# A change to a kernel

A Trainium2 kernel in raw Bass. Each change is traced through the code before it is run; then its result is given, and at the end why.

## The inputs

From the reference program:

~~~python
kernel_name = 'mk_lm_tower_d1_tok_ids256_r4_ae6283'
~~~

The reference program's inputs, by name, type and shape:

~~~text
x: int32 [2, 2048]
L0_tok_shared_embedding: float32 [12504, 64]
L0_tok_hash_weights_table: float32 [25000, 2]
L0_attn_Q: float32 [8, 64, 64]
L0_attn_E: float32 [8, 64, 64]
L0_ffn_ln1_w: float32 [64]
L0_ffn_ln2_w: float32 [64]
L0_ffn_wq: float32 [64, 64]
L0_ffn_wk: float32 [32, 64]
L0_ffn_wv: float32 [32, 64]
L0_ffn_wo: float32 [64, 64]
L0_ffn_router_w: float32 [8, 64]
L0_ffn_w1: float32 [8, 170, 64]
L0_ffn_w2: float32 [8, 64, 170]
L0_ffn_w3: float32 [8, 170, 64]
~~~

## The kernel

This version passes the check below. Parts that the changes do not touch are left out, as marked.

~~~python
from contextlib import ExitStack
import concourse.bass as bass
from concourse import mybir
F32 = mybir.dt.float32
BF16 = mybir.dt.bfloat16
I32 = mybir.dt.int32
U32 = mybir.dt.uint32
ALU = mybir.AluOpType
ACT = mybir.ActivationFunctionType
AX = mybir.AxisListType.X
P = 128
C = 64
NB, T = 2, 2048
BLK = 512
TPB = BLK // P
NBLK = NB * T // BLK
BPS = T // BLK
NT = NB * T // P
LH = 8
NPAIR = LH // 2
NH, NKV, HD = 4, 2, 16
VW = 32
NQK = (NH + NKV) * HD
# ... lines 24 to 26 left out
QPART = [0, 0, 1, 1, 0, 2]
# ... lines 28 to 31 left out
NKT = (NHID + P - 1) // P
HASHP, HASHM, IC, NSPECIAL, VOCAB = 100003, 12500, 4, 4, 25000
HASH_A, HASH_B = (12345, 20011), (6789, 54321)
EPS_LN, EPS_RMS = 1e-5, 1e-6
# ... lines 36 to 41 stand in the diff
    with ExitStack() as ctx:
        def sb(name, shape, dt=F32):
            return ctx.enter_context(nc.sbuf_tensor(name, shape, dt))
        sems = []
        def sem(name, first=1):
            s = ctx.enter_context(nc.semaphore(name))
            if first:
                sems.append(s)
            return s
        ps = ctx.enter_context(nc.psum_tensor("ps", [P, 8, 512], F32))
        bank = [ps[:, i, :] for i in range(8)]
        parts_dram = nc.dram_tensor("qk_parts", (NBLK, NQK, 3, BLK), BF16, kind="Internal").ap()
        ident = sb("ident", [P, P])
        identb = sb("identb", [P, P], BF16)
        keep_t_ge_u = sb("keep_t_ge_u", [P, P])
        h_all = sb("h_all", [P, NT, C])
        x_all = sb("x_all", [P, NT, C])
        Qs = sb("Qs", [KROWS, NBLK, NH, BLK], BF16)
        Ks = sb("Ks", [KROWS, NBLK, NKV, BLK], BF16)
# ... lines 61 to 76 stand in the diff
        AB = sb("AB", [P, 2, BLK], BF16)
        rTe = sb("rTe", [P, BLK])
        rTo = sb("rTo", [P, BLK])
        qh = sb("qh", [P, NPAIR, BLK])
        om = sb("om", [P, 2, NPAIR, P])
        Gs = sb("Gs", [P, NPAIR, BLK])
        oT = sb("oT", [P, 2 * P])
        Cd = sb("Cd", [P, TPB, P])
        keep = sb("keep", [P, NBLK])
# ... lines 86 to 92 stand in the diff
        def weight3(name, n):
            return sb(name, [P, 3, n], BF16)
        lq3 = weight3("lq3", NPAIR * P)
        wqk3 = weight3("wqk3", 2 * NQK)
        wv3 = weight3("wv3", NKV * HD)
# ... lines 98 to 101 left out
        leS = sb("leS", [P, NPAIR, C])
# ... lines 103 to 105 left out
        neg_t_lt_s = sb("neg_t_lt_s", [P, P], BF16)
        neg_s_gt_t = sb("neg_s_gt_t", [P, P], BF16)
        mxc = sb("mxc", [P, NH, TPB, BPS])
        mneg = sb("mneg", [P, 2, NH * TPB])
# ... lines 110 to 116 stand in the diff
        var2 = sb("var2", [P, NT])
        lg = sb("lg", [P, NT, NE])
        pr = sb("pr", [P, NT, NE])
        tk = sb("tk", [P, NT, NE])
        tr = sb("tr", [P, NT, NE])
        cols = sb("cols", [P, 4, NT])
        rank = sb("rank", [P, NE])
# ... lines 124 to 142 stand in the diff
        om_ps, om_ok = sem("om_ps"), sem("om_ok")
        g_ps, g_ok = sem("g_ps"), sem("g_ok")
        inter_done = sem("inter_done")
        oT_ps, oT_ok = sem("oT_ps"), sem("oT_ok")
        on_ps, on_ok = sem("on_ps"), sem("on_ok")
        qk_ps, v_ps, rope_ok, v_ok = sem("qk_ps"), sem("v_ps"), sem("rope_ok"), sem("v_ok")
        cs_in = sem("cs_in")
        p1_ok, parts_ok = sem("p1_ok"), sem("parts_ok")
        parts_out, qk_in = sem("parts_out"), sem("qk_in")
        out_done = sem("out_done")
        qs_free = sem("qs_free")
        mx_ps, mx_ok, m3_ok, mt_ps, mrow_ok, m_in = sem("mx_ps"), sem("mx_ok"), sem("m3_ok"), sem("mt_ps"), sem("mrow_ok"), sem("m_in")
        st_ps, exp_ok, pv_ok = sem("st_ps"), sem("exp_ok"), sem("pv_ok")
        yT_ps, yT_ok, yn_ps, yn_ok = sem("yT_ps"), sem("yT_ok"), sem("yn_ps"), sem("yn_ok")
        xb_ok, xb1_ok, sb_ok, stb, abb_ok = sem("xb_ok"), sem("xb1_ok"), sem("sb_ok"), sem("stb"), sem("abb_ok")
        wo_ps, wo_ok = sem("wo_ps"), sem("wo_ok")
        var2_ok, sd2_ok = sem("var2_ok"), sem("sd2_ok")
        lg_ps, lg_ok, lm_ok, pe_ok, w_ok = sem("lg_ps"), sem("lg_ok"), sem("lm_ok"), sem("pe_ok"), sem("w_ok")
        WT_ps, WT_ok = sem("WT_ps"), sem("WT_ok")
        gu_ps, wb_ps, sg_ok, hu_ok, hh_ok, w2_done = sem("gu_ps"), sem("wb_ps"), sem("sg_ok"), sem("hu_ok"), sem("hh_ok"), sem("w2_done")
        eT_ok, en_ps, fin_ok = sem("eT_ok"), sem("en_ps"), sem("fin_ok")
        block = ctx.enter_context(nc.Block())
# ... lines 165 to 170 stand in the diff
        S_BEFORE = [sum(STEPS[:k]) for k in range(BPS + 1)]
        NM, NS = M_BEFORE[-1], S_BEFORE[-1]
        def m_after(k, s):
            return 0 if k + 1 == BPS else min(len(M_UNITS[k + 1]), len(M_UNITS[k + 1]) * (s + 1) // (STEPS[k] - 2))
        @block.sync
        def _(sp):
            for s in sems:
                sp.sem_inc(s, 1)
            sp.dma_start(xid[:, :], ids).then_inc(consts_in, 16)
            sp.dma_start(leS[:, :, :], le).then_inc(consts_in, 16)
            sp.dma_start(ln1b[:, :], ln1.to_broadcast([P, C])).then_inc(consts_in, 16)
# ... lines 182 to 193 stand in the diff
                sp.dma_start(parts_dram[bass.ts(n, 1), :, :, :].rearrange("a p s t -> (a p) s t"), qkp[:, :, :]).then_inc(parts_out, 16)
                sp.wait_ge(parts_out, at(n, 16, 16))
                for g in range(NTERM):
                    src = parts_dram[bass.ts(n, 1), 0:NH * HD, QPART[g], :].rearrange("a (h d) t -> d (a h) t", d=HD)
                    sp.dma_start(Qs[g * HD:(g + 1) * HD, bass.ts(n, 1), :, :].rearrange("p a h t -> p (a h) t"), src).then_inc(qk_in, 16)
# ... lines 199 to 204 stand in the diff
                    for g in range(3):
                        sp.dma_start(Qs[KSC + g:KSC + g + 1, b * BPS + k, :, :].rearrange("p h (i t) -> p (h i) t", t=P),
                                     mrow[g * NH * TPB:(g + 1) * NH * TPB, :]).then_inc(m_in, 16)
            with sp.Fori(0, NBLK) as n:
                sp.wait_ge(fin_ok, at(n))
                sp.dma_start(outv[:, bass.ts(n, TPB), :], fin[:, :, :]).then_inc(out_done, 16)
            sp.wait_ge(out_done, at(NBLK - 1, 16, 16))
        @block.gpsimd
        def _(pool):
# ... lines 214 to 225 left out
            for e in range(NE):
                nc.gpsimd.memset(rank[:, e:e + 1], float(NE - e))
            pool.drain()
            nc.gpsimd.affine_select(out=neg_t_lt_s[:, :], in_=neg_t_lt_s[:, :], compare_op=ALU.is_ge, fill=NEG,
                                    base=0, pattern=[[-1, P]], channel_multiplier=1)
            nc.gpsimd.affine_select(out=neg_s_gt_t[:, :], in_=neg_s_gt_t[:, :], compare_op=ALU.is_ge, fill=NEG,
                                    base=0, pattern=[[1, P]], channel_multiplier=-1)
            for g in range(NKV):
                nc.gpsimd.memset(Vn[:, :, g * VW + HD:g * VW + HD + 1], 1.0)
# ... lines 235 to 289 stand in the diff
                    act.wait_ge(m_in, at(b, 48 * k, 48 * BPS))
                    a.activation(mrow[:, :], bank[6].bitcast(BF16)[0:3 * NH * TPB, 0:P], ACT.Copy).then_inc(mrow_ok, 1)
                mrow_copy(0)
                for k in range(BPS):
                    for s in range(STEPS[k]):
                        i = S_BEFORE[k] + s
                        off = max(0, s - TPB * k) * P
                        for hp in range(2):
# ... lines 298 to 300 left out
                            a.activation(pexp[:, i % 2, 2 * hp:2 * hp + 2, off:], ps[:, 2 * hp:2 * hp + 2, off:], ACT.Exp,
                                         scale=float(HD) ** -0.5).then_inc(exp_ok, 1)
# ... lines 303 to 306 left out
                    a.activation(yT[:, :], bank[7], ACT.Copy).then_inc(yT_ok, 1)
            with act.Fori(0, NBLK) as n:
# ... lines 309 to 311 left out
                a.activation(Sx[:, :, 2 * C:3 * C], y_all[:, bass.ts(n, TPB), :], ACT.Copy).then_inc(xb1_ok, 1)
                act.wait_ge(stb, at(n))
                act.wait_ge(wo_ps, at(n, 0))
                a.activation(AB[:, :, :], bank[0].bitcast(BF16).rearrange("p (s t) -> p s t", s=2), ACT.Copy).then_inc(abb_ok, 1)
            act.wait_ge(var2_ok, at(0))
            a.activation(var2[:, :], var2[:, :], ACT.Sqrt).then_inc(sd2_ok, 1)
            with act.Fori(0, NBLK) as n:
                act.wait_ge(stb, at(n, NBLK))
                act.wait_ge(xb_ok, at(n))
                a.activation(Sx[:, :, 0:C], hn[:, :, :], ACT.Copy)
                a.activation(Sx[:, :, 2 * C:3 * C], hn[:, :, :], ACT.Copy).then_inc(xb1_ok, 1)
                act.wait_ge(stb, at(n, NBLK + 1))
                act.wait_ge(stb, 1)
                a.activation(ABf[:, bass.ts(n, 1), :, :].rearrange("p a s t -> p (a s) t"),
                             bank[0].bitcast(BF16).rearrange("p (s t) -> p s t", s=2), ACT.Copy).then_inc(abb_ok, 1)
            act.wait_ge(lm_ok, at(0))
            a.activation(pr[:, :, :], lg[:, :, :], ACT.Exp).then_inc(pe_ok, 1)
            with act.Fori(0, NBLK) as n:
                act.wait_ge(WT_ps, at(n))
                act.wait_ge(wb_ps, at(n, 0, NKT))
                a.activation(WT[:, :], bank[7].bitcast(BF16)[0:3 * EW, 0:BLK], ACT.Copy).then_inc(WT_ok, 1)
# ... lines 333 to 338 left out
                a.activation(yT[:, :], bank[6], ACT.Copy).then_inc(eT_ok, 1)
        @block.vector
        def _(dve):
# ... lines 342 to 345 left out
            v.memset(Cd[:, :, :], 0.0)
            v.memset(keep[:, :], 1.0)
            dve.drain()
            for s in range(1, NB + 1):
                v.memset(keep[:, s * BPS - 1:s * BPS], 0.0)
            dve.wait_ge(consts_in, at(0, 96, 16))
            v.tensor_scalar(dig[:, 0, :], xid[:, :], 63, None, ALU.bitwise_and)
            v.tensor_scalar(dig[:, 1, :], xid[:, :], 6, 63, ALU.logical_shift_right, ALU.bitwise_and)
# ... lines 354 to 395 stand in the diff
                v.tensor_tensor(wres[:, 0:n], wtmp[:, 0:n], dst[:, 0, :], ALU.subtract).then_inc(weight_free, 1)
                v.tensor_copy(dst[C:P, 2, :], dst[C:P, 0, :])
                dve.drain()
                v.tensor_copy(dst[:, 1, :], wres[:, 0:n])
# ... lines 400 to 495 stand in the diff
                        i, h, c = M_UNITS[k][u]
                        r = M_BEFORE[k] + u
                        w = BLK if c < k else (i + 1) * P
                        dve.wait_ge(mx_ps, at(b, r + 1, NM))
                        v.tensor_reduce(mxc[:, h, i, c:c + 1], bank[4 + r % 2][:, 0:w], AX, ALU.max).then_inc(mx_ok, 1)
                    if last == len(M_UNITS[k]) and last > first:
# ... lines 502 to 514 left out
                        v.tensor_tensor(m3[:, 2, :], mneg[:, 1, :], m3[:, 1, :], ALU.subtract).then_inc(m3_ok, 1)
                        dve.drain()
                maxima(0, 0, len(M_UNITS[0]))
                for k in range(BPS):
# ... lines 519 to 528 left out
                    v.tensor_tensor(y_all[:, bass.ds(b * (T // P) + k * TPB, TPB), :].rearrange("p t (h d) -> p t h d", h=NH),
                                    yn[:, :, :, 0:HD], bcast(rden[:, :, :], HD), ALU.mult).then_inc(yn_ok, 1)
                    dve.drain()
            def split_rest_b(x):
# ... lines 533 to 536 left out
                v.tensor_tensor(Sx[:, :, 3 * C:4 * C], res[:, :, :], Sx[:, :, C:2 * C], ALU.subtract).then_inc(sb_ok, 1)
# ... lines 538 to 607 left out
            v.tensor_tensor(w3s[:, :, 2, 0:NE], tk[:, :, :], w3s[:, :, 1, 0:NE], ALU.subtract).then_inc(w_ok, 1)
            with dve.Fori(0, NBLK) as n:
                for j in range(NKT):
                    m = min(P, NHID - j * P)
                    dve.wait_ge(sg_ok, at(n, j + 1, NKT))
                    v.tensor_tensor(hu[0:m, j % 2, :], sg[0:m, j % 2, :], bank[2 + j % 2][0:m, :], ALU.mult).then_inc(hu_ok, 1)
# ... lines 614 to 616 left out
                    v.tensor_tensor(hh[0:m, j % 2, :], hu[0:m, j % 2, :], bank[4 + j % 2][0:m, :], ALU.mult).then_inc(hh_ok, 1)
# ... lines 618 to 621 left out
                v.tensor_tensor(sq[:, :, :], xc[:, :, :], en[:, :, 1, :], ALU.add)
                dve.drain()
                dve.wait_ge(out_done, at(n, 0, 16))
                v.tensor_tensor(fin[:, :, :], sq[:, :, :], h_all[:, bass.ts(n, TPB), :], ALU.add).then_inc(fin_ok, 1)
                dve.drain()
        @block.tensor
# ... lines 628 to 703 stand in the diff
                    if first == 0:
                        pe.wait_ge(qk_in, at(b, 12 * 16 * (k + 1), 12 * 16 * BPS))
                    for u in range(first, last):
                        i, h, c = M_UNITS[k][u]
                        r = M_BEFORE[k] + u
                        w = BLK if c < k else (i + 1) * P
                        pe.wait_ge(mx_ok, at(b, r - 1, NM) if r >= 2 else at(b, 0, NM))
                        dst = bank[4 + r % 2]
# ... lines 712 to 769 left out
            def stack_transposes_b(n, r):
                pe.wait_ge(sb_ok, at(n, r + 1))
                pe.wait_ge(abb_ok, at(n, r))
                dst = bank[0].bitcast(BF16).rearrange("p (s t) -> p s t", s=2)
                for t in range(TPB):
                    for s in range(2):
# ... lines 776 to 781 stand in the diff
                pe.wait_ge(wo_ok, at(n, 0))
                for t in range(TPB):
                    for i in range(3):
                        last = mm(bank[1][:, t * C:(t + 1) * C], AB[:, i // 2, t * P:(t + 1) * P], wo3[:, i, :], start=(i == 0), stop=(i == 2))
                last.then_inc(wo_ps, 1)
            pe.wait_ge(wo_ok, at(NBLK - 1))
            with pe.Fori(0, NBLK) as n:
                stack_transposes_b(n, NBLK)
                pe.wait_ge(abb_ok, at(n, NBLK + 1))
# ... lines 791 to 797 left out
            with pe.Fori(0, NBLK) as n:
# ... lines 799 to 804 left out
                def down(j):
# ... lines 806 to 810 left out
                    mm(bank[6][s:s + C, :], w2S[0:m, j, :], hh[0:m, j % 2, :], start=(j < 2), stop=(j >= NKT - 2)).then_inc(w2_done, 1)
                for j in range(NKT):
# ... lines 813 to 820 left out
                    mm(bank[4 + j % 2][0:m, :], selb[:, j * P:j * P + m], WT[:, :], start=True, stop=True).then_inc(wb_ps, 1)
# ... lines 822 to 876 left out
~~~

## The check

Each version is built for the chip and then run in the instruction-level simulator with its race detector on. The run must end, and the outputs must be finite and agree with the reference within bounds. A version can fail by a data race, a semaphore race, a deadlock, NaN or inf, wrong values, a read of memory that it has not written, or a refusal by the build. The simulator fills memory that was never written with NaN and refuses most reads of bytes that still belong to an earlier tile.

## Change 1, to the kernel above

~~~diff
--- before.py
+++ after.py
@@ -36,6 +36,9 @@
 NEG = -1e30
 def at(n, k=1, per=1):
     return per * n + k + 1
+def wait(eng, s, value):
+    if not (isinstance(value, int) and value < 2):
+        eng.wait_ge(s, value)
 def bcast(ap, n):
     return ap.unsqueeze(len(ap.shape)).to_broadcast([*ap.shape, n])
 def program(nc, ids, table, hash_w, lq, le, ln1, ln2, wqk, wrot, wv, wo, wr, w1, w3, w2, sel, cos, sin, out):
@@ -61,16 +64,18 @@
         Vn = sb("Vn", [P, NT, NKV * VW])
         xid = sb("xid", [P, NT], I32)
         dig = sb("dig", [P, 3, NT], I32)
-        hsh = sb("hsh", [P, NT])
-        quo = sb("quo", [P, NT], I32)
-        quf = sb("quf", [P, NT])
+        hsh = sb("hsh", [P, 2, NT])
+        quo = sb("quo", [P, 2, NT], I32)
+        quf = sb("quf", [P, 2, NT])
         rows = sb("rows", [P, NT, 3], U32)
         emb = sb("emb", [P, TPB, 2, C])
         embw = sb("embw", [P, TPB, 2])
         t2 = sb("t2", [P, TPB, 2, C])
         xc = sb("xc", [P, TPB, C])
         sq = sb("sq", [P, TPB, C])
-        st = sb("st", [P, 4, TPB])
+        st = sb("st", [P, 5, TPB])
+        rn = sb("rn", [P, TPB, C])
+        xp = t2[:, :, 0, :]
         rr = sb("rr", [P, TPB, 2 * C])
         res = sb("res", [P, TPB, C])
         Sx = sb("Sx", [P, TPB, 4 * C], BF16)
@@ -86,7 +91,7 @@
         hn = sb("hn", [P, TPB, C])
         ln1b = sb("ln1b", [P, C])
         csb = sb("csb", [NQK, 2, BLK])
-        rp = sb("rp", [NQK, 3, BLK])
+        rp = sb("rp", [NQK, 4, BLK])
         qkp = sb("qkp", [NQK, 3, BLK], BF16)
         wtmp = sb("wtmp", [P, NHID])
         wres = sb("wres", [P, NHID])
@@ -110,7 +115,7 @@
         m3 = sb("m3", [P, 3, NH * TPB], BF16)
         mrow = sb("mrow", [3 * NH * TPB, P], BF16)
         pexp = sb("pexp", [P, 2, NH, BLK])
-        yT = sb("yT", [P, BLK])
+        yT = rTe
         rden = sb("rden", [P, TPB, NH])
         y_all = sb("y_all", [P, NT, C])
         ABf = pexp[:, :, :, :].bitcast(BF16).rearrange("p a h (s t) -> p (a h) s t", s=2)
@@ -124,19 +129,20 @@
         w3s = sb("w3s", [P, NT, 3, EW], BF16)
         WT = sb("WT", [3 * EW, BLK], BF16)
         sg, hu, hh = qh[:, 0:2, :], qh[:, 2:4, :], Gs[:, 0:2, :]
-        fin = sb("fin", [P, TPB, C])
+        fin = rn
         consts_in = sem("consts_in")
         weight_in = sem("weight_in")
         weight_free = sem("weight_free")
         dve_w = sem("dve_w")
         masks_ok = sem("masks_ok")
-        init_ok = sem("init_ok")
+        init_ok, late_ok = sem("init_ok"), sem("late_ok")
         rows_ok = sem("rows_ok")
         gathered = sem("gathered", first=0)
         emb_used = sem("emb_used")
-        var_r, sd_r = sem("var_r"), sem("sd_r")
-        xr_ok, x1_ok, split_ok = sem("xr_ok"), sem("x1_ok"), sem("split_ok")
-        stacked, ab_ok = sem("stacked"), sem("ab_ok")
+        var_r = [sem(f"var_r{i}") for i in range(3)]
+        xr_ok, x1_ok, split_ok, stacked, ab_ok = ([sem(f"{x}{i}") for i in range(2)] for x in ("xr_ok", "x1_ok", "split_ok", "stacked", "ab_ok"))
+        sd_r = [sem(f"sd_r{i}") for i in range(3)]
+        rr_ok, sum_ok = sem("rr_ok"), sem("sum_ok")
         rT_ps, rT_ok = sem("rT_ps"), sem("rT_ok")
         cup_ps, cup_ok = sem("cup_ps"), sem("cup_ok")
         qh_ps, qh_ok = sem("qh_ps"), sem("qh_ok")
@@ -165,6 +171,7 @@
         outv = out.rearrange("b (t p) c -> p (b t) c", p=P)
         WEIGHTS = [(lq, lq3, NPAIR * P), (wqk, wqk3[:, :, 0:NQK], NQK), (wrot, wqk3[:, :, NQK:], NQK), (wv, wv3, NKV * HD),
                    (wo, wo3, C), (wr, wr3, NE), (w1, w13, NHID), (w3, w33, NHID)]
+        WEIGHTS_A = 4
         M_UNITS = [[(i, h, c) for i in range(TPB) for h in range(NH) for c in range(k + 1)] for k in range(BPS)]
         M_BEFORE = [sum(len(u) for u in M_UNITS[:k]) for k in range(BPS + 1)]
         STEPS = [TPB * (k + 1) for k in range(BPS)]
@@ -182,12 +189,14 @@
             sp.dma_start(ln2b[:, :], ln2.to_broadcast([P, C])).then_inc(consts_in, 16)
             sp.dma_start(w2S[:, :, :], w2).then_inc(consts_in, 16)
             sp.dma_start(selb[:, :], sel).then_inc(consts_in, 16)
-            for i, (src, _, n) in enumerate(WEIGHTS):
-                if i:
-                    sp.wait_ge(weight_free, at(i - 1))
-                sp.dma_start(wtmp[:, 0:n], src).then_inc(weight_in, 16)
+            def load_weights(first, last):
+                for i in range(first, last):
+                    src, _, n = WEIGHTS[i]
+                    wait(sp, weight_free, at(i - 1))
+                    sp.dma_start(wtmp[:, 0:n], src).then_inc(weight_in, 16)
+            load_weights(0, WEIGHTS_A)
             with sp.Fori(0, NBLK) as n:
-                sp.wait_ge(rope_ok, at(n, 0))
+                sp.wait_ge(rope_ok, at(n, 0, 2))
                 sp.dma_start(csb[:, 0, :], cos[:, bass.ts(n, BLK)]).then_inc(cs_in, 16)
                 sp.dma_start(csb[:, 1, :], sin[:, bass.ts(n, BLK)]).then_inc(cs_in, 16)
                 sp.wait_ge(parts_ok, at(n))
@@ -199,6 +208,7 @@
                     src = parts_dram[bass.ts(n, 1), NH * HD:NQK, KPART[g], :].rearrange("a (h d) t -> d (a h) t", d=HD)
                     sp.dma_start(Ks[g * HD:(g + 1) * HD, bass.ts(n, 1), :, :].rearrange("p a h t -> p (a h) t"), src).then_inc(qk_in, 16)
             sp.wait_ge(qk_in, at(NBLK - 1, 12 * 16, 12 * 16))
+            load_weights(WEIGHTS_A, len(WEIGHTS))
             for b in range(NB):
                 for k in range(BPS):
                     sp.wait_ge(mrow_ok, at(b, k + 1, BPS))
@@ -235,55 +245,122 @@
             pool.drain()
             nc.gpsimd.tensor_copy(identb[:, :], ident[:, :]).then_inc(masks_ok, 1)
             pool.wait_ge(rows_ok, at(0))
-            for n in range(NBLK):
-                if n:
-                    pool.wait_ge(emb_used, at(n, 0))
+            g = nc.gpsimd
+            def gather(n):
+                wait(pool, emb_used, at(n, 0))
                 for t in range(TPB):
                     for h in range(2):
                         pool.indirect_dma_start(emb[:, t, h, :], None, table,
                                                 bass.IndirectOffsetOnAxis(ap=rows[:, n * TPB + t, h:h + 1], axis=0)).then_inc(gathered, 16)
                     pool.indirect_dma_start(embw[:, t, :], None, hash_w,
                                             bass.IndirectOffsetOnAxis(ap=rows[:, n * TPB + t, 2:3], axis=0)).then_inc(gathered, 16)
+            def rotated(n):
+                pool.wait_ge(rope_ok, at(n, 2, 2))
+                g.tensor_tensor(rp[:, 0, :], rp[:, 1, :], rp[:, 2, :], ALU.add).then_inc(sum_ok, 1)
+                pool.wait_ge(p1_ok, at(n))
+                g.tensor_tensor(rp[:, 3, :], rp[:, 0, :], qkp[:, 0, :], ALU.subtract)
+                pool.drain()
+                g.tensor_copy(qkp[:, 1, :], rp[:, 3, :])
+                pool.drain()
+                g.tensor_tensor(qkp[:, 2, :], rp[:, 3, :], qkp[:, 1, :], ALU.subtract).then_inc(parts_ok, 1)
+            gather(0)
+            gather(1)
+            for n in range(NBLK):
+                if n + 2 < NBLK:
+                    gather(n + 2)
+                rotated(n)
+            for i, (_, dst, n) in enumerate(WEIGHTS):
+                if i < WEIGHTS_A:
+                    continue
+                pool.wait_ge(weight_in, at(0, 16 * (i + 1), 16))
+                g.tensor_copy(dst[:, 0, :], wtmp[:, 0:n])
+                pool.drain()
+                g.tensor_tensor(wres[:, 0:n], wtmp[:, 0:n], dst[:, 0, :], ALU.subtract).then_inc(weight_free, 1)
+                pool.drain()
+                g.tensor_copy(dst[:, 1, :], wres[:, 0:n])
+                pool.drain()
+                g.tensor_tensor(dst[0:C, 2, :], wres[0:C, 0:n], dst[0:C, 1, :], ALU.subtract)
+                g.tensor_copy(dst[C:P, 2, :], dst[C:P, 0, :]).then_inc(late_ok, 1)
+                pool.drain()
         @block.scalar
         def _(act):
             a = nc.scalar
             def split_copies(n, i, src):
-                act.wait_ge(xr_ok, at(n, i, 2))
-                act.wait_ge(stacked, at(n, i - 1, 2))
+                act.wait_ge(xr_ok[i], at(n))
+                if i == 0:
+                    wait(act, stacked[0], at(n - 1))
+                    wait(act, stacked[1], at(n - 2))
+                else:
+                    if isinstance(n, int) and n == NBLK - 1:
+                        act.wait_ge(stacked[1], at(n - 1))
+                    else:
+                        act.wait_ge(stacked[0], at(n + 1))
                 a.activation(Sx[:, :, 0:C], src, ACT.Copy)
-                a.activation(Sx[:, :, 2 * C:3 * C], src, ACT.Copy).then_inc(x1_ok, 1)
-            def sqrt(n, i, k):
-                act.wait_ge(var_r, at(n, i, 3))
-                a.activation(st[:, k, :], st[:, k, :], ACT.Sqrt).then_inc(sd_r, 1)
+                a.activation(Sx[:, :, 2 * C:3 * C], src, ACT.Copy).then_inc(x1_ok[i], 1)
+            def sqrt(n, i):
+                act.wait_ge(var_r[i], at(n))
+                a.activation(st[:, 2 + i, :], st[:, 2 + i, :], ACT.Sqrt).then_inc(sd_r[i], 1)
             def evac_ab(n, i):
-                act.wait_ge(stacked, at(n, i, 2))
-                act.wait_ge(*((v_ps, at(n, 0)) if i == 1 else (qh_ps, at(n, NPAIR, NPAIR))))
-                a.activation(AB[:, :, :], bank[0].bitcast(BF16).rearrange("p (s t) -> p s t", s=2),
-                             ACT.Copy).then_inc(ab_ok, 1)
-            with act.Fori(0, NBLK) as n:
-                sqrt(n, 1, 2)
-                split_copies(n, 1, rr[:, :, 0:C])
-                evac_ab(n, 1)
+                act.wait_ge(stacked[i], at(n))
+                if i == 0:
+                    wait(act, v_ps, at(n - 2))
+                elif not (isinstance(n, int) and n == NBLK - 1):
+                    act.wait_ge(qh_ps, at(n + 1, NPAIR, NPAIR))
+                else:
+                    act.wait_ge(v_ps, at(n - 1))
+                a.activation(AB[:, :, :], bank[0].bitcast(BF16).rearrange("p (s t) -> p s t", s=2), ACT.Copy).then_inc(ab_ok[i], 1)
+            def g_copy(n, c):
+                act.wait_ge(g_ps, at(n, c + 1, TPB))
+                a.activation(Gs[:, :, c * P:(c + 1) * P], bank[6 + c % 2].rearrange("p (a t) -> p a t", a=NPAIR),
+                             ACT.Copy).then_inc(g_ok, 1)
+            def v_copy(n):
+                act.wait_ge(v_ps, at(n))
+                act.wait_ge(v_ps, 1)
+                a.activation(Vn[:, bass.ts(n, TPB), :].rearrange("p t (g w) -> p t g w", g=NKV)[:, :, :, 0:HD],
+                             bank[1][:, 0:TPB * NKV * HD].rearrange("p (t g d) -> p t g d", t=TPB, g=NKV),
+                             ACT.Copy).then_inc(v_ok, 1)
+            def first_part(n):
+                act.wait_ge(sum_ok, at(n))
+                act.wait_ge(parts_out, at(n, 0, 16))
+                a.activation(qkp[:, 0, :], rp[:, 0, :], ACT.Copy).then_inc(p1_ok, 1)
+            def main(n, post, prep):
+                evac_ab(n, 0)
                 for p in range(NPAIR):
                     act.wait_ge(qh_ps, at(n, p + 1, NPAIR))
                     a.activation(qh[:, p, :], bank[2 + p % 2], ACT.Copy).then_inc(qh_ok, 1)
-                for c in range(TPB):
-                    act.wait_ge(g_ps, at(n, c + 1, TPB))
-                    a.activation(Gs[:, :, c * P:(c + 1) * P], bank[6 + c % 2].rearrange("p (a t) -> p a t", a=NPAIR),
-                                 ACT.Copy).then_inc(g_ok, 1)
+                if post:
+                    sqrt(n - 1, 1)
+                g_copy(n, 0)
+                if post:
+                    sqrt(n - 1, 2)
+                g_copy(n, 1)
+                if post:
+                    split_copies(n - 1, 1, hn[:, :, :])
+                g_copy(n, 2)
+                if post:
+                    evac_ab(n - 1, 1)
+                g_copy(n, 3)
+                if prep:
+                    sqrt(n + 1, 0)
+                if prep:
+                    split_copies(n + 1, 0, rn[:, :, :])
                 act.wait_ge(oT_ps, at(n))
-                a.activation(oT[:, :], bank[2][:, 0:2 * P], ACT.Copy).then_inc(oT_ok, 1)
-                sqrt(n, 2, 2)
-                sqrt(n, 3, 3)
-                split_copies(n, 2, hn[:, :, :])
-                evac_ab(n, 2)
-                act.wait_ge(v_ps, at(n))
-                a.activation(Vn[:, bass.ts(n, TPB), :].rearrange("p t (g w) -> p t g w", g=NKV)[:, :, :, 0:HD],
-                             bank[1][:, 0:TPB * NKV * HD].rearrange("p (t g d) -> p t g d", t=TPB, g=NKV),
-                             ACT.Copy).then_inc(v_ok, 1)
-                act.wait_ge(rope_ok, at(n))
-                act.wait_ge(parts_out, at(n, 0, 16))
-                a.activation(qkp[:, 0, :], rp[:, 0, :], ACT.Copy).then_inc(p1_ok, 1)
+                a.activation(oT[:, :], bank[4][:, 0:2 * P], ACT.Copy).then_inc(oT_ok, 1)
+                if post:
+                    v_copy(n - 1)
+                    first_part(n - 1)
+            sqrt(0, 0)
+            split_copies(0, 0, rn[:, :, :])
+            main(0, False, True)
+            with act.Fori(1, NBLK - 1) as n:
+                main(n, True, True)
+            main(NBLK - 1, True, False)
+            sqrt(NBLK - 1, 1)
+            sqrt(NBLK - 1, 2)
+            split_copies(NBLK - 1, 1, hn[:, :, :])
+            evac_ab(NBLK - 1, 1)
+            v_copy(NBLK - 1)
+            first_part(NBLK - 1)
             for b in range(NB):
                 def mrow_copy(k):
                     act.wait_ge(mt_ps, at(b, k + 1, BPS))
@@ -354,42 +431,42 @@
             v.tensor_scalar(dig[:, 2, :], xid[:, :], 12, None, ALU.logical_shift_right)
             dve.drain()
             def reduce_mod(m):
-                v.tensor_scalar(quo[:, :], hsh[:, :], 1.0 / m, None, ALU.mult)
-                dve.drain()
-                v.tensor_copy(quf[:, :], quo[:, :])
-                dve.drain()
-                v.scalar_tensor_tensor(hsh[:, :], quf[:, :], -float(m), hsh[:, :], ALU.mult, ALU.add)
-                dve.drain()
-                v.tensor_scalar(quf[:, :], hsh[:, :], 0.0, float(m), ALU.is_lt, ALU.mult)
-                dve.drain()
-                v.tensor_tensor(hsh[:, :], hsh[:, :], quf[:, :], ALU.add)
-                dve.drain()
-                v.tensor_scalar(quf[:, :], hsh[:, :], float(m), -float(m), ALU.is_ge, ALU.mult)
-                dve.drain()
-                v.tensor_tensor(hsh[:, :], hsh[:, :], quf[:, :], ALU.add)
-                dve.drain()
+                v.tensor_scalar(quo[:, :, :], hsh[:, :, :], 1.0 / m, None, ALU.mult)
+                dve.drain()
+                v.tensor_copy(quf[:, :, :], quo[:, :, :])
+                dve.drain()
+                v.scalar_tensor_tensor(hsh[:, :, :], quf[:, :, :], -float(m), hsh[:, :, :], ALU.mult, ALU.add)
+                dve.drain()
+                v.tensor_scalar(quf[:, :, :], hsh[:, :, :], 0.0, float(m), ALU.is_lt, ALU.mult)
+                dve.drain()
+                v.tensor_tensor(hsh[:, :, :], hsh[:, :, :], quf[:, :, :], ALU.add)
+                dve.drain()
+                v.tensor_scalar(quf[:, :, :], hsh[:, :, :], float(m), -float(m), ALU.is_ge, ALU.mult)
+                dve.drain()
+                v.tensor_tensor(hsh[:, :, :], hsh[:, :, :], quf[:, :, :], ALU.add)
+                dve.drain()
+            c = [[float(a * 64 ** k % HASHP) for k in range(3)] for a in HASH_A]
             for i in range(2):
-                c = [float(HASH_A[i] * 64 ** k % HASHP) for k in range(3)]
-                v.tensor_scalar(hsh[:, :], dig[:, 2, :], c[2], float(HASH_B[i]), ALU.mult, ALU.add)
-                dve.drain()
-                v.scalar_tensor_tensor(hsh[:, :], dig[:, 1, :], c[1], hsh[:, :], ALU.mult, ALU.add)
-                dve.drain()
-                v.scalar_tensor_tensor(hsh[:, :], dig[:, 0, :], c[0], hsh[:, :], ALU.mult, ALU.add)
-                dve.drain()
-                reduce_mod(HASHP)
-                reduce_mod(HASHM)
-                v.tensor_scalar(hsh[:, :], hsh[:, :], float(IC), None, ALU.add)
-                dve.drain()
-                v.tensor_tensor(quf[:, :], xid[:, :], hsh[:, :], ALU.subtract)
-                dve.drain()
-                v.scalar_tensor_tensor(quf[:, :], xid[:, :], float(NSPECIAL), quf[:, :], ALU.is_lt, ALU.mult)
-                dve.drain()
-                v.tensor_tensor(rows[:, :, i], hsh[:, :], quf[:, :], ALU.add)
-                dve.drain()
+                v.tensor_scalar(hsh[:, i, :], dig[:, 2, :], c[i][2], float(HASH_B[i]), ALU.mult, ALU.add)
+            dve.drain()
+            for k in (1, 0):
+                for i in range(2):
+                    v.scalar_tensor_tensor(hsh[:, i, :], dig[:, k, :], c[i][k], hsh[:, i, :], ALU.mult, ALU.add)
+                dve.drain()
+            reduce_mod(HASHP)
+            reduce_mod(HASHM)
+            x2 = xid[:, :].unsqueeze(1).to_broadcast([P, 2, NT])
+            v.tensor_scalar(hsh[:, :, :], hsh[:, :, :], float(IC), None, ALU.add)
+            dve.drain()
+            v.tensor_tensor(quf[:, :, :], x2, hsh[:, :, :], ALU.subtract)
+            dve.drain()
+            v.scalar_tensor_tensor(quf[:, :, :], x2, float(NSPECIAL), quf[:, :, :], ALU.is_lt, ALU.mult)
+            dve.drain()
+            v.tensor_tensor(rows[:, :, 0:2].rearrange("p t i -> p i t"), hsh[:, :, :], quf[:, :, :], ALU.add)
             v.tensor_scalar(rows[:, :, 2], xid[:, :], float(VOCAB - 1), None, ALU.min)
             dve.drain()
-            v.tensor_copy(quf[:, :], quf[:, :]).then_inc(rows_ok, 1)
-            for i, (_, dst, n) in enumerate(WEIGHTS):
+            v.tensor_copy(quf[:, :, :], quf[:, :, :]).then_inc(rows_ok, 1)
+            for i, (_, dst, n) in enumerate(WEIGHTS[:WEIGHTS_A]):
                 dve.wait_ge(weight_in, at(0, 16 * (i + 1), 16))
                 v.tensor_copy(dst[:, 0, :], wtmp[:, 0:n])
                 dve.drain()
@@ -400,96 +477,131 @@
                 dve.drain()
                 v.tensor_tensor(dst[0:C, 2, :], wres[0:C, 0:n], dst[0:C, 1, :], ALU.subtract)
                 dve.drain()
-            v.tensor_copy(quf[:, :], quf[:, :]).then_inc(init_ok, 1)
+            v.tensor_copy(quf[:, :, :], quf[:, :, :]).then_inc(init_ok, 1)
             dve.wait_ge(masks_ok, at(0))
-            def inv_norm(n, i, k, x, eps):
+            def mean_square(n, i, x, eps):
                 v.tensor_tensor(sq[:, :, :], x, x, ALU.mult)
                 dve.drain()
                 v.tensor_reduce(st[:, 1, :], sq[:, :, :], AX, ALU.add)
                 dve.drain()
-                v.tensor_scalar(st[:, k, :], st[:, 1, :], 1.0 / C, eps, ALU.mult, ALU.add).then_inc(var_r, 1)
-                dve.wait_ge(sd_r, at(n, i, 3))
-                v.reciprocal(st[:, k, :], st[:, k, :])
-                dve.drain()
-            def center(x):
+                v.tensor_scalar(st[:, 2 + i, :], st[:, 1, :], 1.0 / C, eps, ALU.mult, ALU.add).then_inc(var_r[i], 1)
+            def inverse(n, i):
+                dve.wait_ge(sd_r[i], at(n))
+                v.reciprocal(st[:, 2 + i, :], st[:, 2 + i, :])
+                dve.drain()
+            def center(dst, x):
                 v.tensor_reduce(st[:, 0, :], x, AX, ALU.add)
                 dve.drain()
                 v.tensor_scalar(st[:, 0, :], st[:, 0, :], -1.0 / C, None, ALU.mult)
                 dve.drain()
-                v.tensor_tensor(xc[:, :, :], x, bcast(st[:, 0, :], C), ALU.add)
+                v.tensor_tensor(dst, x, bcast(st[:, 0, :], C), ALU.add)
                 dve.drain()
             def split_rest(n, i, x):
-                dve.wait_ge(x1_ok, at(n, i, 2))
+                dve.wait_ge(x1_ok[i], at(n))
                 v.tensor_tensor(res[:, :, :], x, Sx[:, :, 0:C], ALU.subtract)
                 dve.drain()
                 v.tensor_copy(Sx[:, :, C:2 * C], res[:, :, :])
                 dve.drain()
-                v.tensor_tensor(Sx[:, :, 3 * C:4 * C], res[:, :, :], Sx[:, :, C:2 * C], ALU.subtract).then_inc(split_ok, 1)
-            with dve.Fori(0, NBLK) as n:
-                h0 = h_all[:, bass.ts(n, TPB), :]
+                v.tensor_tensor(Sx[:, :, 3 * C:4 * C], res[:, :, :], Sx[:, :, C:2 * C], ALU.subtract).then_inc(split_ok[i], 1)
+                dve.drain()
+            def block_of(x, n):
+                return x[:, bass.ds(n * TPB, TPB), :]
+            def prep_embed(n):
+                h0 = block_of(h_all, n)
                 dve.wait_ge(gathered, 16 * 3 * TPB * (n + 1))
                 v.tensor_tensor(t2[:, :, :, :], emb[:, :, :, :], bcast(embw[:, :, :], C), ALU.mult).then_inc(emb_used, 1)
                 dve.drain()
                 v.tensor_tensor(h0, t2[:, :, 0, :], t2[:, :, 1, :], ALU.add)
                 dve.drain()
-                center(h0)
-                inv_norm(n, 1, 2, xc[:, :, :], EPS_LN)
-                dve.wait_ge(g_ps, at(n, 0, TPB))
-                v.tensor_tensor(rr[:, :, 0:C], xc[:, :, :], bcast(st[:, 2, :], C), ALU.mult).then_inc(xr_ok, 1)
-                v.tensor_tensor(rr[:, :, C:2 * C], xc[:, :, :], bcast(st[:, 2, :], C), ALU.mult)
-                dve.drain()
-                split_rest(n, 1, rr[:, :, 0:C])
+                center(xp, h0)
+                mean_square(n, 0, xp, EPS_LN)
+            def prep_norm(n):
+                inverse(n, 0)
+                v.tensor_tensor(rn[:, :, :], xp, bcast(st[:, 2, :], C), ALU.mult).then_inc(xr_ok[0], 1)
+                dve.drain()
+                split_rest(n, 0, rn[:, :, :])
+            def post_add(n):
+                h = block_of(h_all, n).rearrange("p (s m) d -> p m s d", s=2)
+                dve.wait_ge(on_ps, at(n))
+                v.tensor_tensor(h, h, bank[5][:, 0:2 * P].rearrange("p (m s d) -> p m s d", m=2, s=2), ALU.add).then_inc(on_ok, 1)
+                dve.drain()
+            def post_center(n):
+                center(xc[:, :, :], block_of(h_all, n))
+                mean_square(n, 1, xc[:, :, :], EPS_LN)
+            def post_norm(n):
+                inverse(n, 1)
+                v.tensor_tensor(block_of(x_all, n), xc[:, :, :], bcast(st[:, 3, :], C), ALU.mult)
+                dve.drain()
+                mean_square(n, 2, block_of(x_all, n), EPS_RMS)
+            def post_split(n):
+                inverse(n, 2)
+                v.tensor_tensor(xc[:, :, :], block_of(x_all, n), bcast(st[:, 4, :], C), ALU.mult)
+                dve.drain()
+                v.tensor_tensor(hn[:, :, :], xc[:, :, :], ln1b[:, :].unsqueeze(1).to_broadcast([P, TPB, C]), ALU.mult).then_inc(xr_ok[1], 1)
+                dve.drain()
+                split_rest(n, 1, hn[:, :, :])
+            def post_rotate(n):
+                dve.wait_ge(qk_ps, at(n))
+                dve.wait_ge(cs_in, at(n, 32, 32))
+                wait(dve, sum_ok, at(n, 0))
+                v.tensor_tensor(rp[:, 1, :], bank[2][0:NQK, :], csb[:, 0, :], ALU.mult).then_inc(rope_ok, 1)
+                v.tensor_tensor(rp[:, 2, :], bank[3][0:NQK, :], csb[:, 1, :], ALU.mult).then_inc(rope_ok, 1)
+            def omega_mask(n, c):
+                for e in range(2):
+                    dve.wait_ge(om_ps, at(n, 2 * c + e + 1, 2 * TPB))
+                    wait(dve, g_ps, at(n, c, TPB))
+                    v.tensor_tensor(om[:, e, :, :], bank[4 + e].rearrange("p (a t) -> p a t", a=NPAIR),
+                                    keep_t_ge_u[:, :].unsqueeze(1).to_broadcast([P, NPAIR, P]), ALU.mult).then_inc(om_ok, 1)
+            def double_r(n):
+                wait(dve, g_ps, at(n, 0, TPB))
+                v.tensor_copy(rr[:, :, 0:C], rn[:, :, :]).then_inc(rr_ok, 1)
+                v.tensor_copy(rr[:, :, C:2 * C], rn[:, :, :]).then_inc(rr_ok, 1)
+            def main(n, post, prep):
                 dve.wait_ge(rT_ps, at(n))
                 v.tensor_copy(rTe[0:C, :], bank[1][0:C, :])
                 v.tensor_copy(rTo[C:P, :], bank[1][C:P, :]).then_inc(rT_ok, 1)
+                if prep:
+                    prep_embed(n + 1)
                 dve.wait_ge(cup_ps, at(n))
                 for c in range(TPB - 1):
                     for s in (slice(0, C), slice(C, P)):
                         last = v.tensor_tensor(Cd[s, c + 1, s], Cd[s, c, s], bank[1][s, c * C:(c + 1) * C], ALU.add)
                     dve.drain()
                 last.then_inc(cup_ok, 1)
-                for c in range(TPB):
-                    for e in range(2):
-                        dve.wait_ge(om_ps, at(n, 2 * c + e + 1, 2 * TPB))
-                        if c:
-                            dve.wait_ge(g_ps, at(n, c, TPB))
-                        v.tensor_tensor(om[:, e, :, :], bank[4 + e].rearrange("p (a t) -> p a t", a=NPAIR),
-                                        keep_t_ge_u[:, :].unsqueeze(1).to_broadcast([P, NPAIR, P]), ALU.mult).then_inc(om_ok, 1)
-                    if c == 0:
-                        dve.wait_ge(inter_done, at(n, 1, TPB))
-                        for s in (slice(0, C), slice(C, P)):
-                            v.tensor_tensor(Cd[s, 0, s], Cd[s, 3, s], bank[1][s, 3 * C:4 * C], ALU.add)
-                        dve.drain()
-                        for s in (slice(0, C), slice(C, P)):
-                            last = v.tensor_scalar(Cd[s, 0, s], Cd[s, 0, s], keep[s, bass.ts(n, 1)], None, ALU.mult)
-                        last.then_inc(cup_ok, 1)
-                dve.wait_ge(on_ps, at(n))
-                v.tensor_tensor(h0.rearrange("p (s m) d -> p m s d", s=2), h0.rearrange("p (s m) d -> p m s d", s=2),
-                                bank[3][:, 0:2 * P].rearrange("p (m s d) -> p m s d", m=2, s=2), ALU.add).then_inc(on_ok, 1)
-                dve.drain()
-                center(h0)
-                inv_norm(n, 2, 2, xc[:, :, :], EPS_LN)
-                z = x_all[:, bass.ts(n, TPB), :]
-                v.tensor_tensor(z, xc[:, :, :], bcast(st[:, 2, :], C), ALU.mult)
-                dve.drain()
-                inv_norm(n, 3, 3, z, EPS_RMS)
-                v.tensor_tensor(xc[:, :, :], z, bcast(st[:, 3, :], C), ALU.mult)
-                dve.drain()
-                v.tensor_tensor(hn[:, :, :], xc[:, :, :], ln1b[:, :].unsqueeze(1).to_broadcast([P, TPB, C]), ALU.mult).then_inc(xr_ok, 1)
-                dve.drain()
-                split_rest(n, 2, hn[:, :, :])
-                dve.wait_ge(qk_ps, at(n))
-                dve.wait_ge(cs_in, at(n, 32, 32))
-                v.tensor_tensor(rp[:, 1, :], bank[2][0:NQK, :], csb[:, 0, :], ALU.mult)
-                v.tensor_tensor(rp[:, 2, :], bank[3][0:NQK, :], csb[:, 1, :], ALU.mult)
-                dve.drain()
-                v.tensor_tensor(rp[:, 0, :], rp[:, 1, :], rp[:, 2, :], ALU.add).then_inc(rope_ok, 1)
-                dve.wait_ge(p1_ok, at(n))
-                v.tensor_tensor(rp[:, 1, :], rp[:, 0, :], qkp[:, 0, :], ALU.subtract)
-                dve.drain()
-                v.tensor_copy(qkp[:, 1, :], rp[:, 1, :])
-                dve.drain()
-                v.tensor_tensor(qkp[:, 2, :], rp[:, 1, :], qkp[:, 1, :], ALU.subtract).then_inc(parts_ok, 1)
+                omega_mask(n, 0)
+                dve.wait_ge(inter_done, at(n, 1, TPB))
+                for s in (slice(0, C), slice(C, P)):
+                    v.tensor_tensor(Cd[s, 0, s], Cd[s, 3, s], bank[1][s, 3 * C:4 * C], ALU.add)
+                dve.drain()
+                for s in (slice(0, C), slice(C, P)):
+                    last = v.tensor_scalar(Cd[s, 0, s], Cd[s, 0, s], keep[s, bass.ds(n, 1)], None, ALU.mult)
+                last.then_inc(cup_ok, 1)
+                dve.drain()
+                if post:
+                    post_center(n - 1)
+                omega_mask(n, 1)
+                if post:
+                    post_norm(n - 1)
+                omega_mask(n, 2)
+                if post:
+                    post_split(n - 1)
+                omega_mask(n, 3)
+                if prep:
+                    prep_norm(n + 1)
+                post_add(n)
+                if prep:
+                    double_r(n + 1)
+                if post:
+                    post_rotate(n - 1)
+            prep_embed(0)
+            prep_norm(0)
+            double_r(0)
+            main(0, False, True)
+            with dve.Fori(1, NBLK - 1) as n:
+                main(n, True, True)
+            main(NBLK - 1, True, False)
+            for post_step in (post_center, post_norm, post_split, post_rotate):
+                post_step(NBLK - 1)
             for b in range(NB):
                 def maxima(k, first, last):
                     for u in range(first, last):
@@ -628,76 +740,93 @@
         def _(pe):
             mm = nc.tensor.matmul
             def stack_transposes(n, i):
-                pe.wait_ge(split_ok, at(n, i, 2))
-                pe.wait_ge(ab_ok, at(n, i - 1, 2))
+                pe.wait_ge(split_ok[i], at(n))
+                if i == 0:
+                    wait(pe, ab_ok[1], at(n - 2))
+                elif isinstance(n, int) and n == NBLK - 1:
+                    pe.wait_ge(ab_ok[1], at(n - 1))
+                else:
+                    pe.wait_ge(ab_ok[0], at(n + 1))
                 dst = bank[0].bitcast(BF16).rearrange("p (s t) -> p s t", s=2)
                 for t in range(TPB):
                     for s in range(2):
                         last = nc.tensor.transpose(dst[:, s, t * P:(t + 1) * P], Sx[:, t, s * P:(s + 1) * P], identb[:, :])
-                last.then_inc(stacked, 1)
+                last.then_inc(stacked[i], 1)
             def split3(dst, w, cols, x):
                 for k in range(3):
                     last = mm(dst, w[:, k, cols], AB[:, k // 2, x], start=(k == 0), stop=(k == 2))
                 return last
-            pe.wait_ge(init_ok, at(0))
-            pe.wait_ge(masks_ok, at(0))
-            pe.wait_ge(consts_in, at(0, 96, 16))
-            with pe.Fori(0, NBLK) as n:
-                stack_transposes(n, 1)
-                pe.wait_ge(v_ok, at(n, 0))
+            def omega(n, c):
+                for e, rT in enumerate((rTe, rTo)):
+                    wait(pe, om_ok, at(n, 2 * (c - 1) + e + 1, 2 * TPB))
+                    mm(bank[4 + e], rT[:, c * P:(c + 1) * P], qh[:, :, c * P:(c + 1) * P], start=True, stop=True).then_inc(om_ps, 1)
+            def qk_products(n):
+                pe.wait_ge(ab_ok[1], at(n))
+                split3(bank[2][0:NQK, :], wqk3, slice(0, NQK), slice(0, BLK))
+                split3(bank[3][0:NQK, :], wqk3, slice(NQK, 2 * NQK), slice(0, BLK)).then_inc(qk_ps, 1)
+            def v_products(n):
+                for t in range(TPB):
+                    for k in range(3):
+                        last = mm(bank[1][:, t * NKV * HD:(t + 1) * NKV * HD], AB[:, k // 2, t * P:(t + 1) * P], wv3[:, k, :],
+                                  start=(k == 0), stop=(k == 2))
+                last.then_inc(v_ps, 1)
+            def main(n, post):
+                stack_transposes(n, 0)
+                pe.wait_ge(rr_ok, at(n, 2, 2))
+                wait(pe, v_ok, at(n - 2))
                 for t in range(TPB):
                     last = nc.tensor.transpose(bank[1][:, t * P:(t + 1) * P], rr[:, t, :], ident[:, :])
                 last.then_inc(rT_ps, 1)
-                pe.wait_ge(ab_ok, at(n, 1, 2))
-                pe.wait_ge(rope_ok, at(n, 0))
+                pe.wait_ge(ab_ok[0], at(n))
+                wait(pe, rope_ok, at(n - 2, 2, 2))
                 for p in range(NPAIR):
                     if p >= 2:
                         pe.wait_ge(qh_ok, at(n, p - 1, NPAIR))
-                    last = split3(bank[2 + p % 2], lq3, slice(p * P, (p + 1) * P), slice(0, BLK))
-                    last.then_inc(qh_ps, 1)
+                    split3(bank[2 + p % 2], lq3, slice(p * P, (p + 1) * P), slice(0, BLK)).then_inc(qh_ps, 1)
                 pe.wait_ge(rT_ok, at(n))
                 for c in range(TPB):
                     last = mm(bank[1][:, c * C:(c + 1) * C], rr[:, c, :], rr[:, c, 0:C], start=True, stop=True)
                 last.then_inc(cup_ps, 1)
                 pe.wait_ge(qh_ok, at(n, NPAIR, NPAIR))
-                def omega(c):
-                    for e, rT in enumerate((rTe, rTo)):
-                        pe.wait_ge(om_ok, at(n, 2 * (c - 1) + e + 1, 2 * TPB))
-                        last = mm(bank[4 + e], rT[:, c * P:(c + 1) * P], qh[:, :, c * P:(c + 1) * P], start=True, stop=True)
-                        last.then_inc(om_ps, 1)
-                omega(0)
+                wait(pe, on_ok, at(n, 0))
+                omega(n, 0)
                 pe.wait_ge(cup_ok, at(n, 1, 2))
                 for c in range(TPB):
-                    pe.wait_ge(g_ok, at(n, c - 1, TPB))
+                    wait(pe, g_ok, at(n, c - 1, TPB))
                     mm(bank[6 + c % 2], Cd[:, c, :], qh[:, :, c * P:(c + 1) * P], start=True, stop=False).then_inc(inter_done, 1)
                     if c + 1 < TPB:
-                        omega(c + 1)
+                        omega(n, c + 1)
+                    elif post:
+                        stack_transposes(n - 1, 1)
                     for e in range(2):
                         pe.wait_ge(om_ok, at(n, 2 * c + e + 1, 2 * TPB))
                         last = mm(bank[6 + c % 2][e * C:(e + 1) * C, :], rr[:, c, 0:C], om[:, e, :, :], start=False, stop=True)
                     last.then_inc(g_ps, 1)
+                if post:
+                    qk_products(n - 1)
                 pe.wait_ge(g_ok, at(n, TPB, TPB))
                 for p in range(NPAIR):
                     for s in range(2):
-                        last = mm(bank[2][s * C:(s + 1) * C, 0:2 * P], leS[:, p, :], Gs[:, p, s * 2 * P:(s + 1) * 2 * P],
+                        last = mm(bank[4][s * C:(s + 1) * C, 0:2 * P], leS[:, p, :], Gs[:, p, s * 2 * P:(s + 1) * 2 * P],
                                   start=(p == 0), stop=(p == NPAIR - 1))
                 last.then_inc(oT_ps, 1)
+                if post:
+                    pe.wait_ge(cup_ok, at(n, 2, 2))
+                    v_products(n - 1)
                 pe.wait_ge(oT_ok, at(n))
                 for m in range(2):
-                    last = nc.tensor.transpose(bank[3][:, m * P:(m + 1) * P], oT[:, m * P:(m + 1) * P], ident[:, :])
+                    last = nc.tensor.transpose(bank[5][:, m * P:(m + 1) * P], oT[:, m * P:(m + 1) * P], ident[:, :])
                 last.then_inc(on_ps, 1)
-                stack_transposes(n, 2)
-                pe.wait_ge(ab_ok, at(n, 2, 2))
-                split3(bank[2][0:NQK, :], wqk3, slice(0, NQK), slice(0, BLK))
-                pe.wait_ge(on_ok, at(n))
-                split3(bank[3][0:NQK, :], wqk3, slice(NQK, 2 * NQK), slice(0, BLK)).then_inc(qk_ps, 1)
-                pe.wait_ge(cup_ok, at(n, 2, 2))
-                for t in range(TPB):
-                    for k in range(3):
-                        last = mm(bank[1][:, t * NKV * HD:(t + 1) * NKV * HD], AB[:, k // 2, t * P:(t + 1) * P], wv3[:, k, :],
-                                  start=(k == 0), stop=(k == 2))
-                last.then_inc(v_ps, 1)
-            pe.wait_ge(rope_ok, at(NBLK - 1))
+            pe.wait_ge(init_ok, at(0))
+            pe.wait_ge(masks_ok, at(0))
+            pe.wait_ge(consts_in, at(0, 96, 16))
+            main(0, False)
+            with pe.Fori(1, NBLK) as n:
+                main(n, True)
+            stack_transposes(NBLK - 1, 1)
+            qk_products(NBLK - 1)
+            v_products(NBLK - 1)
+            pe.wait_ge(rope_ok, at(NBLK - 1, 2, 2))
             pe.wait_ge(v_ok, at(NBLK - 1))
             for b in range(NB):
                 def max_units(k, first, last):
@@ -776,6 +905,7 @@
                         last = nc.tensor.transpose(dst[:, s, t * P:(t + 1) * P], Sx[:, t, s * P:(s + 1) * P], identb[:, :])
                 last.then_inc(stb, 1)
             pe.wait_ge(exp_ok, at(NB - 1, 2 * NS, 2 * NS))
+            pe.wait_ge(late_ok, at(0, 4))
             with pe.Fori(0, NBLK) as n:
                 stack_transposes_b(n, 0)
                 pe.wait_ge(abb_ok, at(n))
~~~

### Trace

1. Hunks in order.
- `wait` helper: skips integer targets below 2.
- Buffers: `hsh/quo/quf` gain a length-2 axis, `st` has 5 rows, `rn` is new, `xp` is a view of `t2`, `rp` has 4 rows, `yT = rTe`, `fin = rn`.
- Semaphores: `late_ok`, `rr_ok` and `sum_ok` are new; `var_r`/`sd_r` become three; `xr_ok, x1_ok, split_ok, stacked, ab_ok` become pairs.
- SP: 4 weights early, 4 after the block loop; `rope_ok` counts 2 per block.
- Pool: gathers interleaved with `rotated(n)`, then the late weight splits.
- ACT, DVE, PE: software pipeline, block n's main part beside block n-1's post part and block n+1's preparation; `oT` moves to bank 4, `on` to bank 5.
- Hash on both halves at once; PE waits `late_ok` before phase two.

2. Counts. Every listed semaphore starts at 1, and `at(n)` = n+2 means n+1 increments. The skipped targets are at most 1, which the initial increment alone gives, so no order is lost. In a Fori the target is not an int: n=1 gives `v_ok` at(-1)=1 and `rope_ok` at(-1,2,2)=1, both met.

3. Hash. Digit 2 starts each half, then `for k in (1, 0)` adds the others with a drain between them. `c[i][k]` matches the old constants. `x2` broadcasts `xid` with step 0 over the pair. The output view `"p t i -> p i t"` puts half i into `rows[:, :, i]`. Drains separate every dependent pair, and `rows_ok` comes after one.

4. Gathers. Is single-buffered `emb` overwritten? `gather(1)` waits `emb_used` ≥ 2, which is `prep_embed(0)`; `gather(2)` waits 3, from `prep_embed(1)` in DVE main(0). DVE waits 192(n+1) on `gathered`, and no later gather can start before that block's read, so the count is exact. Could Pool block DVE? DVE main(2) needs gather(3), which follows `rotated(0)`; that needs `rope_ok` 3 and ACT `first_part(0)`, both in main(1). No cycle.

5. Bank 0 and `Sx`. PE order is stack(n,0), then stack(n-1,1) within c=3. Stack(n-1,1) waits `ab_ok[0]` at(n). Stack(n+1,0) waits `ab_ok[1]` at(n-1). For n=0 to 1, main(0) has already waited `ab_ok[0]` at(0). At the end stack(7,1) waits `ab_ok[1]` at(6). ACT's `Sx` writes wait for the preceding stack: (n-1,1) waits `stacked[0]` at(n), and (n+1,0) waits `stacked[1]` at(n-1). The last one, integer 7, waits `stacked[1]` at(6). Each stacked value implies the earlier `split_ok`, which covers DVE's reads.

6. `AB`. evac(n,0) waits `v_ps` at(n-2), the last reader in PE main(n-1). evac(n-1,1) waits `qh_ps` at(n,4,4). evac(7,1) waits `v_ps` at(6). All readers are covered.

7. Middle trip, n=3, as a deadlock test.
- DVE masks c=0, writes `var_r[1]` for block 2, then masks c=1 after g_ps c=0.
- ACT does sqrt(2,1) after the qh copies, then g_copy 0, sqrt(2,2), g_copy 1, split_copies(2,1).
- DVE `post_norm` sits between masks 1 and 2, `post_split` between 2 and 3. sqrt(2,2) needs only g_ps c=0. split_copies(2,1) needs g_ps c=1, whose masks precede `post_split`.
- PE at c=3 needs `g_ok` for c=1, reached after sqrt(2,2); then stack(2,1) needs `split_ok[1]`, issued before DVE's mask 3. The omega for c=3 was issued in c=2, so mask 3 can run.
- evac(2,1) needs stack(2,1) only, and g_copy 3 follows g_ps c=3.
- sqrt(4,0) and split(4,0) follow, `prep_norm(4)` completes, `oT` and `on` follow, then `post_add`.

The trip completes.

8. Banks 1, 2, 3. qh products at n wait `rope_ok` at(n-2,2,2), target 2n-1, that is 2n-2 increments: both rotations of block n-2. `qk_products(n-1)` follows `qh_ok` at(n,4,4). Bank 1: transposes wait `v_ok` at(n-2); cup products wait `rT_ok`; `v_products(n-1)` waits `cup_ok` at(n,2,2), after DVE's last bank-1 read.

9. Banks 4 and 5. `oT` is written after the PE waited all eight `om_ok` of block n, so the mask reads are over. Bank 5 transposes wait `oT_ok`. Omega(n,0) waits `on_ok` at(n,0), n increments, and this implies the `oT` copy. Attention's first use of bank 5 waits `rope_ok` at(7,2,2); `post_rotate(7)` is behind `post_add(7)` in DVE order, with drains. The PSUM rule of one engine per bank and quadrant in the Trainium skill's PSUM page is kept.

10. `rr`, `rn`, `st`, `Cd`. `double_r(n+1)` waits g_ps target 4n+5, all four of block n. PE waits both `rr_ok` increments. `xp` lives from `prep_embed(n+1)` to `prep_norm(n+1)`, with no printed `t2` write between. Rows 2, 3 and 4 of `st` keep the three roots apart; rows 0 and 1 are reused behind drains. `Cd[:, 0]` is rewritten after `inter_done` c=0 and drained.

11. Rotation. `post_rotate` waits `sum_ok` at(n,0), so `rp` 1 and 2 are free. Pool rewrites row 0 after its own earlier wait on `p1_ok`. Pool's read-back of row 0 follows `sum_ok` → ACT → `p1_ok`. `qkp` 1 and 2 are written after `p1_ok(n)`, and ACT waited `parts_out` at(n,0,16) first. All operands are SBUF on 96 partitions, legal for GpSimd. SP refills `csb` at 2n+1, after both products.

12. Late weights. `weight_free` gets 4 increments from DVE, then 4 from Pool. Load 4 waits target 5 and load 5 waits 6, each increment caused by the preceding load, so no mix. `wres` passes to Pool after `rotated(7)`, later than DVE's init. The Trainium skill's GPSIMD page warns that consecutive Pool instructions do not synchronise across cores. Dependent steps here have drains. Only the last pair, `dst[0:C, 2, :]` then `dst[C:P, 2, :]`, shares one increment. The increment rides on the second: does it cover cores 0-3? The page has all eight cores signal completion, idle ones with a dummy request, and each core takes its share in sequence, so the increment follows both. `late_ok` target at(0,4)=5 is four weights; the printed readers of the late group come after it.

13. Aliases. `yT` is written only in attention, after `rTe`'s last omega. `rn` as `fin` is written under `out_done` in the final loop.

14. Unseen. `center` now takes two arguments and several semaphores are lists; lines 538 to 607 are left out, so any call there cannot be judged. SBUF growth is about 400 bytes: `yT` returns 2 KiB and `rp` takes 2 KiB.

15. No fault survives. The riskiest new access is PE's stack(n-1,1) into bank 0 inside c=3, closed by `pe.wait_ge(ab_ok[0], at(n + 1))` together with DVE issuing `post_split` before mask 3. The next is Pool's late split, closed by `pe.wait_ge(late_ok, at(0, 4))`. The forecast is a pass, with residual doubt over the omitted lines and the Pool completion pair.

Verdict before the run: it passes the check (chance of passing: 82 in 100).

### Result

The version passed the check.

## Why change 1 passed

A near version deadlocked:

~~~text
DeadlockException: Deadlock detected!
simulate(): machine quiescent with 7 timeline(s) still parked — deadlock:
  Core 0: SP waits for PL, PL waits for DVE, DVE waits for SP.
  The program has branches, so an instruction said to be still to come may never run.
  Core 0: SP is stuck at I-159 (DMACopy, kernel.py:194): weight_free (Sem102) is 5 and must be >= 6. PL I-744 (TensorTensor, kernel.py:274) would add 1, but comes 170 instructions after I-493, where PL is stuck; 3 more instructions would add to it.
[cut]
~~~

From that version to this one (the hunks that bear on the fault; 17 others are left out):

~~~diff
--- before.py
+++ after.py
@@ -189,10 +190,12 @@
             sp.dma_start(w2S[:, :, :], w2).then_inc(consts_in, 16)
             sp.dma_start(selb[:, :], sel).then_inc(consts_in, 16)
-            for i, (src, _, n) in enumerate(WEIGHTS):
-                if i:
-                    sp.wait_ge(weight_free, at(i - 1))
-                sp.dma_start(wtmp[:, 0:n], src).then_inc(weight_in, 16)
+            def load_weights(first, last):
+                for i in range(first, last):
+                    src, _, n = WEIGHTS[i]
+                    wait(sp, weight_free, at(i - 1))
+                    sp.dma_start(wtmp[:, 0:n], src).then_inc(weight_in, 16)
+            load_weights(0, WEIGHTS_A)
             with sp.Fori(0, NBLK) as n:
-                sp.wait_ge(rope_ok, at(n, 0))
+                sp.wait_ge(rope_ok, at(n, 0, 2))
                 sp.dma_start(csb[:, 0, :], cos[:, bass.ts(n, BLK)]).then_inc(cs_in, 16)
                 sp.dma_start(csb[:, 1, :], sin[:, bass.ts(n, BLK)]).then_inc(cs_in, 16)
@@ -206,4 +209,5 @@
                     sp.dma_start(Ks[g * HD:(g + 1) * HD, bass.ts(n, 1), :, :].rearrange("p a h t -> p (a h) t"), src).then_inc(qk_in, 16)
             sp.wait_ge(qk_in, at(NBLK - 1, 12 * 16, 12 * 16))
+            load_weights(WEIGHTS_A, len(WEIGHTS))
             for b in range(NB):
                 for k in range(BPS):
~~~

Four late weights are now split by Pool, and only after all its `rotated(n)` calls. The easiest place to break is SP's program order. `wtmp` is one buffer, so load 5 waits `weight_free` at(4) = 6: the initial 1, four DVE increments, one Pool increment.

The near version placed all eight loads before SP's block loop. Its message shows SP at the `weight_free` wait with 5 where 6 is needed, and the Pool increment 170 instructions beyond Pool's stuck point, with 3 more after it. "PL waits for DVE, DVE waits for SP" names no semaphores. Likely Pool waits `rope_ok` in `rotated(0)`, and DVE waits `cs_in` in `post_rotate(0)`, whose cos and sin loads sit in the SP loop not yet entered.

The passing version keeps the same wait but places it well. `load_weights(0, WEIGHTS_A)` needs only DVE's increments. `load_weights(WEIGHTS_A, len(WEIGHTS))` follows the block loop and the `qk_in` wait, when every `cs_in` and `parts_out` transfer that the rotations need has been issued. Load 4 then waits for 5, already reached, and Pool is free to supply 6, 7 and 8.

The deciding rule comes from the code and the message: an in-order queue must not wait on an increment that needs a later instruction of that queue.

The trace in hindsight. The forecast was right. Step 12 counted `weight_free` correctly, but never tested where the late loads stand in SP's order, the one risk the near version shows; step 1 only noted it.

Step 7 is false twice. "sqrt(2,2) needs only g_ps c=0": it also waits `var_r[2]` at(2), from `post_norm`. "evac(2,1) needs stack(2,1) only": it also waits `qh_ps` at(3,4,4) = 17. Both are met, so the trip stands.

Step 13 is false: "`yT` is written only in attention"; the copy from `bank[6]` with `eT_ok` also writes it.

Step 14 rested on left-out lines, and its doubt about `center` and list semaphores is settled by the pass. Step 12's Pool completion argument is an inference that the simulator pass does not settle for the chip.

To carry over. When the consumer of a single-buffer load moves to the end of another engine's program, check that the loading queue does not wait for it before issuing transfers which that engine's earlier work needs.
